# A change to a kernel

A Trainium2 kernel in raw Bass. Each change is traced through the code before it is run; then its result is given, and at the end why.

## The inputs

From the reference program:

~~~python
kernel_name = 'mk_decoder_postln_d2_seqx_r8_660d67'
~~~

The reference program's inputs, by name, type and shape:

~~~text
x: float32 [4, 256, 256]
ctx_512: float32 [4, 256, 64]
L0_attn_Wq: float32 [256, 256]
L0_attn_Wk: float32 [64, 256]
L0_attn_Wv: float32 [64, 256]
L0_attn_memory: float32 [64, 64]
L0_attn_memory_norm: float32 [64, 1]
L0_attn_memory_weight: float32 [1]
L0_xattn_Wq: float32 [64, 64]
L0_xattn_Wk: float32 [64, 64]
L0_xattn_gamma_raw: float32 []
L0_ffn_w_gate: float32 [256, 8]
L0_ffn_wi_0: float32 [8, 256, 128]
L0_ffn_wi_1: float32 [8, 256, 128]
L0_ffn_wo: float32 [8, 128, 256]
L1_attn_rms1_w: float32 [256]
L1_attn_rms2_w: float32 [256]
L1_attn_Wq: float32 [256, 1536]
L1_attn_Wk: float32 [256, 1536]
L1_attn_Wv: float32 [256, 3072]
L1_attn_Wa: float32 [256, 32]
L1_attn_Wb: float32 [256, 32]
L1_attn_Wg: float32 [256, 3072]
L1_attn_dt_bias: float32 [32]
L1_attn_A_log: float32 [32]
L1_attn_conv_q_w: float32 [1536, 4]
L1_attn_conv_k_w: float32 [1536, 4]
L1_attn_conv_v_w: float32 [3072, 4]
L1_attn_gnorm_w: float32 [96]
L1_attn_Wo: float32 [3072, 256]
L1_attn_W1: float32 [256, 704]
L1_attn_W3: float32 [256, 704]
L1_attn_W2: float32 [704, 256]
L1_xattn_Wq: float32 [256, 256]
L1_xattn_Wkv_expand: float32 [512, 64]
L1_xattn_Wout: float32 [256, 256]
L1_ffn_router_w: float32 [8, 256]
L1_ffn_shared_gate: float32 [176, 256]
L1_ffn_shared_up: float32 [176, 256]
L1_ffn_shared_down: float32 [256, 176]
L1_ffn_w_gate: float32 [8, 176, 256]
L1_ffn_w_up: float32 [8, 176, 256]
L1_ffn_w_down: float32 [8, 256, 176]
~~~

## The kernel

This version passes the check below. Parts that the changes do not touch are left out, as marked.

~~~python
import numpy as np
import concourse.bass as bass
from concourse import mybir
from contextlib import ExitStack
F32 = mybir.dt.float32
BF16 = mybir.dt.bfloat16
ALU = mybir.AluOpType
ACT = mybir.ActivationFunctionType
AX = mybir.AxisListType
P = 128
B, S, D = 4, 256, 256
N = B * S
NT = N // P
ST = S // P
DC = D // P
DCTX = 64
LN_EPS = 1e-5
class Steps:
    def __init__(self, eng, sem, passed):
        self.eng, self.sem, self.passed, self.base, self.k = eng, sem, passed, 0, 0
    def done(self, ins):
        ins.then_inc(self.sem, 1)
        self.k += 1
    def wait(self, alone=False, behind=0):
        self.eng.wait_ge(self.sem, self.base + self.k - behind)
        if alone:
            self.eng.sem_inc(self.passed, 1)
    def enter(self, i, per):
        self.before, self.per = self.base + self.k, per
# ... lines 30 to 33 left out
def build(nc, A, out, stages=6, start=0):
    ctx = ExitStack()
    with ctx:
        def sb(name, shape, dt=F32):
            return ctx.enter_context(nc.sbuf_tensor(name, shape, dt))
        def sem(name):
            return ctx.enter_context(nc.semaphore(name))
# ... lines 41 to 45 left out
        def wk(name, shape, dt=F32):
            n = int(np.prod(shape[1:]))
            words = -(-n // (2 if dt == BF16 else 1))
            words += words % 2
            ap = arena[0:shape[0], arena_at[0]:arena_at[0] + words]
            arena_at[0] += words
            assert arena_at[0] <= ARENA, (name, arena_at[0])
            ap = (ap.bitcast(BF16) if dt == BF16 else ap)[:, 0:n]
            dims = " ".join(f"d{i}" for i in range(1, len(shape)))
            return ap.rearrange(f"p ({dims}) -> p {dims}", **{f"d{i}": shape[i] for i in range(1, len(shape))})
        ps = ctx.enter_context(nc.psum_tensor("ps", [P, 8, 512], F32))
        bank = [ps[:, i, :] for i in range(8)]
# ... lines 58 to 60 left out
        res = sb("res", [P, NT, D])
        ident = sb("ident", [P, P])
        ident_bf = sb("ident_bf", [P, P], BF16)
        stats = sb("stats", [P, NT, 6])
        mv = sb("mv", [P, NT, 2])
        rstd = sb("rstd", [P, NT])
        dve_steps = sem("dve_steps")
        pool_steps = sem("pool_steps")
        act_steps = sem("act_steps")
        dve_passed = sem("dve_passed")
        pool_passed = sem("pool_passed")
        x_loaded = sem("x_loaded")
        consts_ready = sem("consts_ready")
        var_ready = sem("var_ready")
        rstd_ready = sem("rstd_ready")
        ln_done = sem("ln_done")
# ... lines 77 to 89 stand in the diff
            dve.tensor_scalar(rstd[:, :], mv[:, :, 1], LN_EPS, None, ALU.add).then_inc(var_ready, 1)
            dve.wait_ge(rstd_ready, layer)
            st.done(dve.reciprocal(rstd[:, :], rstd[:, :]))
            st.wait()
            for t in range(NT):
                dve.tensor_scalar(x_tok[:, t, :], res[:, t, :], mv[:, t, 0:1], rstd[:, t:t + 1],
                                  ALU.subtract, ALU.mult).then_inc(ln_done, 1)
        def rstd_act(act, layer):
            act.wait_ge(var_ready, layer)
            act.activation(rstd[:, :], rstd[:, :], ACT.Sqrt).then_inc(rstd_ready, 1)
        def transpose_x_pe(pe, layer):
            for half in range(2):
                for c in range(DC):
                    for j in range(4):
                        t = 4 * half + j
                        if c == 0:
                            pe.wait_ge(ln_done, NT * layer + t + 1)
# ... lines 107 to 109 left out
        def store_xT_act(act, turn, reorder):
            n = 0
            for half in range(2):
                for c in range(DC):
# ... lines 114 to 119 left out
                    act.activation(dst, src, ACT.Copy).then_inc(xT_ready, 1)
# ... lines 121 to 405 left out
        def attn0_act(act):
# ... lines 407 to 409 left out
            def store_q(t):
                act.wait_ge(a0_proj, PROJ[f"q{t}"])
                act.activation(a0_qtok[:, t, :], bank[6][:, 0:QW], ACT.Copy).then_inc(a0_act_stored, 1)
# ... lines 413 to 427 left out
            for n in range(2 * QC):
                act.wait_ge(a0_proj, PROJ[f"qA{n}"])
                act.activation(a0_qA[:, n % QC, (n // QC) * 512:(n // QC + 1) * 512], bank[1 + n][:, :], ACT.Copy)\
# ... lines 431 to 438 left out
            def queries(x):
# ... lines 440 to 442 left out
                act.activation(a0_qm[:, x % 2, :], bank[SB + q_slot[x] % TB][:, 0:S], ACT.Copy).then_inc(a0_probs, 1)
            def ctx_sigmoids():
                act.wait_ge(x1_loaded, 32)
                act.activation(x1_g[:, 1:2], x1_g[:, 0:1], ACT.Sigmoid).then_inc(x1_gamma, 1)
                act.wait_ge(x1_sim_ready, B)
                act.activation(x1_sig[:, :, :, :].rearrange("p b a n -> p (b a n)"),
                               x1_sim[:, :, :, :].rearrange("p b a n -> p (b a n)"), ACT.Sigmoid).then_inc(x1_sig_ready, 1)
            def adjacency_T(b):
                act.wait_ge(a0_scores_T, a_slot[b] + 1)
                act.wait_ge(x1_gamma, 2)
                act.activation(x1_sim[:, b, :, :].rearrange("p a n -> p (a n)"), bank[SB + a_slot[b] % TB][:, :],
                               ACT.Copy, scale=x1_g[:, 2:3]).then_inc(a0_probs, 1)
            for h in range(STEPS0):
                if h == 2:
                    ctx_sigmoids()
                for x in outputs_at(h):
# ... lines 459 to 461 left out
                    act.activation(a0_oT[:, :], bank[7][:, 0:S], ACT.Copy).then_inc(a0_oT_ready, 1)
# ... lines 463 to 469 left out
        def attn0_pool(pool):
# ... lines 471 to 477 left out
            st.done(pool.tensor_tensor(res[:, :, :], res[:, :, :], x_tok[:, :, :], ALU.add))
            st.wait()
            def add_adjacency(b):
                both, flat = x1_sim[:, b, :, :], "p a n -> p (a n)"
                pool.wait_ge(a0_probs, a_slot[b] + 1)
                pool.tensor_tensor(x1_sig[:, b, :, :].rearrange(flat), x1_sig[:, b, :, :].rearrange(flat),
                                   x1_g[:, 2:3].to_broadcast([P, ST * S]), ALU.mult).then_inc(x1_scaled, 1)
                pool.wait_ge(x1_scaled, b + 1)
                pool.tensor_tensor(both.rearrange(flat), both.rearrange(flat), x1_sig[:, b, :, :].rearrange(flat),
                                   ALU.add).then_inc(x1_summed, 1)
            sums = {x: b for b in range(B) for x in range(len(CHUNKS))
                    if last_head[x] + TLAG + 2 >= ADJ_STEP[b] + 1 and (x == 0 or last_head[x - 1] + TLAG + 2 < ADJ_STEP[b] + 1)}
            for x, (b, c, nh) in enumerate(CHUNKS):
# ... lines 491 to 493 left out
                for a in range(ST):
                    out_t = res[:, b * ST + a, :].rearrange("p (g n) -> p g n", g=NQ)\
                        [:, :, c * HC * DH:(c * HC + nh) * DH]
                    ins = pool.tensor_tensor(out_t, out_t, a0_o[:, x % 2, a * NQ:(a + 1) * NQ, 0:nh * DH], ALU.add)
                ins.then_inc(a0_o_added, 1)
        MH = DH + 1
        def attn0_dve(dve):
# ... lines 501 to 503 left out
            st.done(dve.tensor_scalar(a0_w[:, 2:3], a0_w[:, 1:2], 1.0, None, ALU.add))
# ... lines 505 to 507 left out
            st.done(dve.tensor_scalar(a0_w[:, 3:4], a0_w[:, 2:3], -1.0, 1.0, ALU.mult, ALU.add))
            def store_qk(b, at):
# ... lines 510 to 512 left out
                dve.tensor_copy(x1_qk[:, b % 2, :], bank[at][0:DCTX, :]).then_inc(x1_qk_ready, 1)
            def store_sim(b, at):
                dve.wait_ge(x1_scores, b + 1)
                dve.tensor_scalar(x1_sim[:, b, :, :].rearrange("p a n -> p (a n)"), bank[at][:, :], X1_SCALE, None,
# ... lines 517 to 528 left out
            def drop_top(n):
                top, src = top_of(n)
                if n % ROUNDS == ROUNDS - 1:
                    dve.sem_inc(x1_steps, 1)
# ... lines 533 to 549 left out
            def store_k(half):
                dve.wait_ge(a0_proj, PROJ[f"k0{half}"])
                for hl in range(HC):
                    ins = dve.tensor_scalar(a0_km[:, hl, half * 512:(half + 1) * 512], bank[half][:, :],
                                            a0_kscale[:, hl:hl + 1], a0_kone[:, hl:hl + 1], ALU.mult, ALU.add)
# ... lines 555 to 590 left out
            def elu():
                dve.wait_ge(a0_exp, 2)
                st.done(dve.tensor_scalar(a0_neg[:, :, :], a0_qA[:, :, :], 0.0, -1.0, ALU.max, ALU.add))
                st.wait()
                dve.tensor_tensor(a0_elu[:, :, :], a0_elu[:, :, :], a0_neg[:, :, :], ALU.add).then_inc(a0_elu_ready, 1)
            def memory_part(t):
# ... lines 597 to 602 left out
                dve.tensor_tensor(res[:, t, :].rearrange("p (g n) -> p g n", n=DKV), dots[:, :, 0:DKV],
                                  a0_den[:, t, :].unsqueeze(2).to_broadcast([P, NQ, DKV]), ALU.mult)\
                    .then_inc(a0_mem_read, 1)
            def norm(x):
# ... lines 607 to 614 left out
                dve.tensor_tensor(a0_o[:, x % 2, :, 0:nh * DH].rearrange("p a (h d) -> p a h d", d=DH),
                                  o[:, :, :, 0:DH],
                                  a0_ri[:, x % 2, :, 0:nh].unsqueeze(3).to_broadcast([P, ST * NQ, nh, DH]),
                                  ALU.mult).then_inc(a0_max, 1)
            for h in range(STEPS0):
# ... lines 620 to 643 left out
                if h == 3:
                    dve.wait_ge(x1_gamma, 1)
                    dve.tensor_scalar(x1_g[:, 2:3], x1_g[:, 1:2], 0.5, None, ALU.mult)
                    dve.tensor_scalar(x1_g[:, 3:4], x1_g[:, 1:2], -1.0, 2.0, ALU.mult, ALU.add).then_inc(x1_gamma, 1)
            dve.wait_ge(a0_o_added, len(CHUNKS))
        def xattn0_dve(dve):
            st_ = chains["dve"]
            dve.wait_ge(x1_summed, B)
            dve.wait_ge(ln_done, 2 * NT)
# ... lines 653 to 660 left out
        E, DFF = 8, 128
# ... lines 662 to 669 left out
        def choose_two_dve(dve):
# ... lines 671 to 681 left out
            dve.sem_inc(rt_shifted, 1)
# ... lines 683 to 729 left out
        def moe0_stream(sp):
            with sp.Fori(0, E // 2) as e2:
                for i in range(2):
# ... lines 733 to 738 left out
                    sp.dma_start(m2_wo[i][:, :].unsqueeze(1),
                                 A["m2_wo"].rearrange("e p n -> p e n")[:, bass.ds(e, 1), :]).then_inc(m2_w[i], 16)
        def moe0_pe(pe):
            pe.sem_inc(m2_down, 8)
# ... lines 743 to 749 left out
            with pe.Fori(0, E // 2) as e2:
                for i in range(2):
                    e = e2 * 2 + i
                    def up(half):
                        pe.wait_ge(m2_hidden, e * 2 + half + 1)
                        for j in range(2):
                            for c in range(DC):
                                ins = pe.matmul(bank[2 * half + j][:, :], m2_wi[j][i][:, c, :],
                                                x_T[:, c, half * 512:(half + 1) * 512],
                                                start=(c == 0), stop=(c == DC - 1))
                        ins.then_inc(m2_up, 1)
                    def down(half):
                        pe.wait_ge(m2_hidden, e * 2 + half + 3)
                        for pair in range(2):
                            pe.wait_ge(m2_added, e * 4 + half * 2 + pair + 1)
                            for j in range(2):
                                ins = pe.matmul(bank[4 + 2 * half + pair][:, j * D:(j + 1) * D],
                                                m2_hid[half][:, (2 * pair + j) * P:(2 * pair + j + 1) * P],
                                                m2_wo[i][:, :], start=True, stop=True)
                            ins.then_inc(m2_down, 1)
# ... lines 770 to 781 left out
        def moe0_dve(dve):
            st = chains["dve"]
            dve.sem_inc(m2_hidden, 2)
            dve.sem_inc(m2_added, 4)
# ... lines 786 to 807 left out
            dve.wait_ge(m2_added, E * 4 + 4)
        arena_at[0] = 0
        H, DK, DV = 32, 48, 96
        HG, CK, NC, NB = 4, 64, 4, 2
# ... lines 812 to 917 left out
        def at(name, i):
            n, per = nth[name]
            return i * per + n
        def after(eng, name, i):
            if 0 <= i < NI:
                eng.wait_ge(G[name], at(name, i))
# ... lines 924 to 942 left out
        def rms_act(act, time, src):
# ... lines 944 to 946 left out
            for t in range(NT):
                if time == 0:
                    act.wait_ge(ln_done, NT * GDN_AT + t + 1)
# ... lines 950 to 955 left out
            for half in range(2):
                for c in range(DC):
# ... lines 958 to 963 left out
                    act.activation(dst, src_, ACT.Copy, scale=g3_rms[:, time, c:c + 1]).then_inc(rms_T, 1)
        def rms_dve(dve, time, src):
            st = chains["dve"]
            dve.wait_ge(rms_sum, NT * (time + 1))
            dve.tensor_scalar(g3_ms[:, :], g3_ms[:, :], 1.0 / D, 1e-5, ALU.mult, ALU.add).then_inc(rms_ms, 1)
# ... lines 969 to 995 left out
        def gdn_stream(sp):
# ... lines 997 to 1005 left out
            sp.wait_ge(ln_done, NT * (GDN_AT + 1))
# ... lines 1007 to 1031 left out
        def gdn_pe(pe):
# ... lines 1033 to 1328 left out
            for n in range(2 * FC):
                ic, half = n // 2, n % 2
# ... lines 1331 to 1350 left out
        def gdn_act(act):
# ... lines 1352 to 1366 left out
            for s in range(NI + 2):
# ... lines 1368 to 1370 left out
                def spread(name, x, y, m, w):
# ... lines 1372 to 1374 left out
                    act.activation(y[:, m, :, :], p, ACT.Copy, scale=g3_cw[:, hg, w + m, CS - 1:CS]).then_inc(G[name], 1)
# ... lines 1376 to 1419 left out
                def evict(src, name, dst):
                    after(act, src, j)
                    p = bank[2] if src[0] == "d" else bank[3]
                    act.activation(dst.rearrange("p h v -> p (h v)"), p[:, 0:GV], ACT.Copy).then_inc(G[name], 1)
                def gate(c):
                    after(act, f"g{c}", j)
                    act.activation(gt[:, c * HG:(c + 1) * HG, :].rearrange("p h v -> p (h v)"),
                                   bank_of(f"g{c}", j)[:, 0:GV], ACT.Silu).then_inc(G[f"gs{c}"], 1)
# ... lines 1428 to 1434 left out
                def keys(x):
# ... lines 1436 to 1439 left out
                    act.activation(kd[i % 2][:, 8 * x:8 * x + 8, :].rearrange("p u d -> p (u d)"),
                                   bank_of(f"tkk{x}", i)[:, :], ACT.Copy).then_inc(G[f"kd{x}"], 1)
# ... lines 1442 to 1527 left out
        def gdn_pool(pool):
# ... lines 1529 to 1531 left out
            pool.tensor_copy(x_tok[:, :, :], res[:, :, :]).then_inc(x_moved, 1)
# ... lines 1533 to 1536 left out
            pool.sem_inc(g3_cleared, 1)
# ... lines 1538 to 1547 left out
            for s in range(NI + 2):
                i, j, k = s, s - 1, s - 2
                front, back, outp = i < NI, 0 <= j < NI, 0 <= k < NI
                def decay_state(c):
                    hg, bp = j // 2, j % 2
                    after(pool, "S0" if c == 1 else "Sa1", j)
                    pool.tensor_tensor(Sd[:, :, :, :], St[:, :, :, :],
                                       egB[:, :, NC * bp + c, 2 * hg:2 * hg + 2].unsqueeze(3)
                                       .to_broadcast([P, NB, 2, DV]), ALU.mult).then_inc(G[f"Sd{c}"], 1)
# ... lines 1557 to 1580 left out
                def scale_keys():
                    after(pool, "cc", i)
                    after(pool, "kd1", i)
                    pool.tensor_tensor(kd[i % 2][:, :, :], kd[i % 2][:, :, :],
                                       cd[:, :].unsqueeze(2).to_broadcast([P, U, KP]), ALU.mult).then_inc(G["kdc"], 1)
# ... lines 1586 to 1590 left out
                def pairs():
# ... lines 1592 to 1599 left out
                    pool.tensor_tensor(W_c[:, :, :], W_c[:, :, :], ident_blk[:, :].unsqueeze(1).to_broadcast([P, U, BLK]),
                                       ALU.add).then_inc(G["T1"], 1)
# ... lines 1602 to 1626 left out
        def gdn_dve(dve):
# ... lines 1628 to 1641 left out
            dve.tensor_scalar(g3_t2[:, :, :], g3_t2[:, :, :], 1.0, None, ALU.add).then_inc(t3_one, 1)
# ... lines 1643 to 1653 left out
            for s in range(NI + 2):
                i, j, k = s, s - 1, s - 2
                front, back, outp = i < NI, 0 <= j < NI, 0 <= k < NI
                def conv(name, x, y, w, m, tap):
                    after(dve, f"c{name}{m}{tap - 1}" if tap else f"x{name}{m}", i)
                    dve.scalar_tensor_tensor(y[:, m, :, :], x[:, m, :, tap:tap + S], g3_cw[:, i // 2, w + m, tap:tap + 1],
                                             y[:, m, :, :], ALU.mult, ALU.add).then_inc(G[f"c{name}{m}{tap}"], 1)
# ... lines 1661 to 1678 left out
                def key_factors():
# ... lines 1680 to 1693 left out
                    dve.tensor_tensor(by_chunk(cd[:, :]), by_chunk(cc[:, :]),
                                      tabs[:, 3, NC * bp:NC * bp + NC, HG * hg:HG * hg + HG], ALU.mult)\
                        .then_inc(G["cc"], 1)
                def query_factors():
                    after(dve, "sqq1", i)
                    after(dve, "ms", i - 2)
                    st_.done(dve.tensor_reduce(ssq[i % 2][:, :], sqq[:, :, :], AX.X, ALU.add))
                    st_.wait()
                    dve.tensor_scalar(ssq[i % 2][:, :], ssq[i % 2][:, :], 1e-6, 1e-5 * DK, ALU.add, ALU.mult)\
# ... lines 1703 to 1707 left out
                def mask(n):
                    after(dve, f"y{n}", j)
                    dve.tensor_tensor(Yc[:, :, :], bank[0][:, 0:U * 16].rearrange("p (u n) -> p u n", u=U),
                                      y_mask[:, n, :].unsqueeze(1).to_broadcast([P, U, 16]), ALU.mult)\
# ... lines 1712 to 1722 left out
                def values(c):
# ... lines 1724 to 1727 left out
                    dve.tensor_tensor(R[:, c * HG:(c + 1) * HG, :],
                                      bank_of(f"tv{c}", j)[:, 0:GV].rearrange("p (h v) -> p h v", h=HG),
                                      irk[:, c * HG:(c + 1) * HG].unsqueeze(2).to_broadcast([P, HG, DV]), ALU.mult)\
# ... lines 1731 to 1735 left out
                def growth(c):
                    hg, bp = j // 2, j % 2
                    return tabs[:, 2, NC * bp + c, HG * hg:HG * hg + HG].rearrange("p (m hh) -> p hh m", hh=2)\
                        .unsqueeze(3).to_broadcast([P, 2, 2, DV])
# ... lines 1740 to 1750 left out
                def add_state(c):
# ... lines 1752 to 1754 left out
                    dve.tensor_tensor(St[:, :, :, :].rearrange("p b m v -> p b (m v)"),
                                      Sd[:, :, :, :].rearrange("p b m v -> p b (m v)"), ps[:, 0:2, 0:2 * DV], ALU.add)\
                        .then_inc(G[f"Sa{c}"], 1)
                def add_output(c):
# ... lines 1759 to 1761 left out
                    dve.tensor_tensor(Xc, Xc, bank[3][:, 0:GV].rearrange("p (h v) -> p h v", h=HG), ALU.add)\
# ... lines 1763 to 1782 left out
                def add_result(x):
                    after(dve, f"ou{x}", k)
                    t = NC * (k % 2) + 2 * x
                    if k >= 2:
                        after(dve, f"res{x}", k - 2)
                    dst = res[:, t:t + 2, :].rearrange("p t n -> p (t n)")
                    dve.tensor_tensor(dst, dst, bank_of(f"ou{x}", k)[:, :], ALU.add).then_inc(G[f"res{x}"], 1)
# ... lines 1790 to 1880 left out
            rms_dve(dve, 1, res)
            dve.wait_ge(rms_tok, 2 * NT)
            for half in range(2):
                st_.done(dve.tensor_tensor(x_tok[:, 4 * half:4 * half + 4, :], x_tok[:, 4 * half:4 * half + 4, :],
                                           res[:, 4 * half:4 * half + 4, :], ALU.add))
            for n in range(2 * FC):
                ic, half = n // 2, n % 2
                w_ = min(P, FF - ic * P)
                dve.wait_ge(f3_silu, n + 1)
                dve.tensor_tensor(f3_hid[0:w_, ic, half * 512:(half + 1) * 512], f3_act[n % 2][0:w_, :],
                                  bank[2 * (n % 2) + 1][0:w_, :], ALU.mult).then_inc(f3_hidden, 1)
            st_.wait()
            for n in range(4):
                dve.wait_ge(f3_down, n + 1)
                ins = dve.tensor_tensor(res[:, 2 * n:2 * n + 2, :].rearrange("p t n -> p (t n)"), bank[4 + n][:, :],
                                        x_tok[:, 2 * n:2 * n + 2, :].rearrange("p t n -> p (t n)"), ALU.add)
            st_.done(ins)
            st_.wait()
        def constants3_pool(pool):
# ... lines 1900 to 1911 left out
            for b in range(NB):
# ... lines 1913 to 1929 left out
            pool.sem_inc(g3_masks, 1)
# ... lines 1931 to 2019 left out
        def xattn1_pe(pe):
# ... lines 2021 to 2036 left out
            def scores(h):
                b, c = CH4[h]
                for u in units4_of(h):
# ... lines 2040 to 2042 left out
                    pe.matmul(s_bank[:, 0:PW], ident_bf[:, :], causal_bf[:, :], start=True, stop=False)
# ... lines 2044 to 2059 left out
            def scores_T(group):
                for u in group:
                    pe.wait_ge(x4_probs, max(q4_slot[u // XG], t4_slot[u] - XTB) + 1)
                    t_bank = bank[XB + t4_slot[u] % XTB]
                    pe.matmul(t_bank[:, 0:PW], ident_bf[:, :], causalT_bf[:, :], start=True, stop=False)
# ... lines 2065 to 2121 left out
        def xattn1_act(act):
            act.wait_ge(x4_cleared, 1)
            for n in range(0, 4, 2):
                act.wait_ge(x4_proj, 8 + n + 1)
                act.activation(x4_vx[:, 2 * n:2 * n + 2, :, 0:XD],
                               bank[n][:, :].rearrange("p (t h d) -> p t h d", t=2, h=XH), ACT.Copy)\
                    .then_inc(x4_act_stored, 1)
            for n in range(0, 4, 2):
                act.wait_ge(x4_proj, 12 + n + 1)
                act.activation(x4_qtok[:, 2 * n:2 * n + 2, :].rearrange("p t (h d) -> p t h d", d=XR)[:, :, :, 0:XD],
                               bank[4 + n][:, :].rearrange("p (t h d) -> p t h d", t=2, d=XD), ACT.Copy)\
                    .then_inc(x4_act_stored, 1)
            for n in range(0, 8, 2):
                act.wait_ge(x4_proj, 16 + n + 1)
                act.activation(x4_qA[:, n % 4, n // 4 * 512:(n // 4 + 1) * 512], bank[n][:, :], ACT.Copy)\
                    .then_inc(x4_act_stored, 1)
            for h in range(STEPS4):
                for x in chunk4(h - XLAG - 2):
# ... lines 2140 to 2142 left out
                    act.activation(x4_oT[:, :], bank[7][:, 0:S], ACT.Copy).then_inc(x4_oT_ready, 1)
                for x in chunk4(h - 1):
# ... lines 2145 to 2147 left out
                    act.activation(x4_qm[:, x % 3, :], bank[XB + q4_slot[x] % XTB][:, 0:S], ACT.Copy)\
# ... lines 2149 to 2156 left out
            for n in range(4):
                act.wait_ge(x4_of_blocks, n + 1)
                act.activation(x4_of[:, n % 2, (n // 2) * 512:(n // 2 + 1) * 512]
                               .rearrange("p (k b t) -> p b k t", k=4, b=2),
                               bank[n][:, :].rearrange("p (b k t) -> p b k t", k=4, b=2), ACT.Copy)\
# ... lines 2162 to 2169 left out
        def xattn1_dve(dve):
# ... lines 2171 to 2193 left out
            def norm(x):
# ... lines 2195 to 2201 left out
                dve.tensor_tensor(x4_o[:, b * ST:(b + 1) * ST, XG * c:XG * c + XG, :], o[:, :, :, 0:XD],
                                  x4_ri[:, x % 2, :, :].unsqueeze(3).to_broadcast([P, ST, XG, XD]), ALU.mult)\
# ... lines 2204 to 2209 left out
            for n in range(4):
                dve.wait_ge(x4_result, n + 1)
                ins = dve.tensor_tensor(res[:, 2 * n:2 * n + 2, :].rearrange("p t n -> p (t n)"), bank[4 + n][:, :],
                                        x_tok[:, 2 * n:2 * n + 2, :].rearrange("p t n -> p (t n)"), ALU.add)
# ... lines 2214 to 2216 left out
        IW = 176
        IC = 2
        IP = IW // IC
        m5_router = sb("m5_router", [P, DC, E])
        m5_sh = sb("m5_sh", [P, 2, DC, IW])
        m5_shd = sb("m5_shd", [IP, IC, D])
        m5_words = 2 * 2 * DC * IW + 2 * IC * D + E * DC * IW + E * IC * D // 2
        arena_at[0] = ARENA - 2 * DC * FF - m5_words
        m5_stage = [wk(f"m5_stage{i}", [P, 2, DC, IW]) for i in range(2)]
        m5_staged = [wk(f"m5_staged{i}", [IP, IC, D]) for i in range(2)]
        m5_gu = wk("m5_gu", [P, E, 2 * DC * IW], BF16)
        m5_dn = wk("m5_dn", [IP, E, IC * D], BF16)
# ... lines 2229 to 2245 stand in the diff
        m5_logits = sem("m5_logits")
        m5_logits_read = sem("m5_logits_read")
        m5_s_up = sem("m5_s_up")
        m5_s_sig = sem("m5_s_sig")
        m5_s_hid = sem("m5_s_hid")
        m5_s_down = sem("m5_s_down")
        m5_s_added = sem("m5_s_added")
        m5_up = sem("m5_up")
        m5_ge = sem("m5_ge")
        m5_sg = sem("m5_sg")
        m5_ue = sem("m5_ue")
        m5_he = sem("m5_he")
        m5_down = sem("m5_down")
        m5_de = sem("m5_de")
        m5_mul = sem("m5_mul")
        m5_acc = sem("m5_acc")
        def moe1_sync(sp):
            for dst, src in ((m5_router[:, :, :], A["m5_routerT"].rearrange("(c p) n -> p c n", p=P)),
                             (m5_sh[:, 0, :, :], A["m5_sgT"].rearrange("(c p) n -> p c n", p=P)),
                             (m5_sh[:, 1, :, :], A["m5_suT"].rearrange("(c p) n -> p c n", p=P)),
                             (m5_shd[:, :, :], A["m5_sdT"].rearrange("(c p) n -> p c n", p=IP))):
                sp.dma_start(dst, src).then_inc(m5_loaded, 16)
        def moe1_stream(sp):
            with sp.Fori(0, E // 2) as e2:
                for i in range(2):
                    e = e2 * 2 + i
                    sp.wait_ge(m5_cast, e + 1)
                    for j, name in enumerate(("m5_wgT", "m5_wuT")):
                        sp.dma_start(m5_stage[i][:, j, :, :].unsqueeze(1),
                                     A[name].rearrange("e (c p) n -> p e c n", p=P)[:, bass.ds(e, 1), :, :])\
                            .then_inc(m5_arrived[i], 16)
                    sp.dma_start(m5_staged[i][:, :, :].unsqueeze(1),
                                 A["m5_wdT"].rearrange("e (c p) n -> p e c n", p=IP)[:, bass.ds(e, 1), :, :])\
                        .then_inc(m5_arrived[i], 16)
        def moe1_cast_pool(pool):
            pool.sem_inc(m5_cast, 2)
            with pool.Fori(0, E // 2) as e2:
                for i in range(2):
                    e = e2 * 2 + i
                    pool.wait_ge(m5_arrived[i], (e2 + 1) * 48)
                    pool.sem_inc(pool_passed, 1)
                    pool.tensor_copy(m5_gu[:, bass.ds(e, 1), :].rearrange("p a n -> p (a n)"),
                                     m5_stage[i][:, :, :, :].rearrange("p j c n -> p (j c n)"))
                    pool.tensor_copy(m5_dn[:, bass.ds(e, 1), :].rearrange("p a n -> p (a n)"),
                                     m5_staged[i][:, :, :].rearrange("p c n -> p (c n)")).then_inc(m5_cast, 1)
        def moe1_pe(pe):
            pe.wait_ge(m5_loaded, 64)
            for t in range(NT):
                for c in range(DC):
                    ins = pe.matmul(bank[4][:, t * E:(t + 1) * E], x_T[:, c, t * P:(t + 1) * P], m5_router[:, c, :],
                                    start=(c == 0), stop=(c == DC - 1))
            ins.then_inc(m5_logits, 1)
            for u in range(4):
                half, ic = u // 2, u % 2
                if u >= 2:
                    pe.wait_ge(m5_s_hid, u - 1)
                for j in range(2):
                    for c in range(DC):
                        ins = pe.matmul(bank[2 * (u % 2) + j][0:IP, :], m5_sh[:, j, c, ic * IP:(ic + 1) * IP],
                                        x_T[:, c, half * 512:(half + 1) * 512], start=(c == 0), stop=(c == DC - 1))
                ins.then_inc(m5_s_up, 1)
            pe.wait_ge(m5_logits_read, 1)
            for q in range(4):
                half = q // 2
                pe.wait_ge(m5_s_hid, 2 * half + 2)
                for j in range(2):
                    t = 2 * (q % 2) + j
                    for ic in range(IC):
# ... lines 2314 to 2346 stand in the diff
            for u in range(4):
                if u >= 2:
# ... lines 2349 to 2367 stand in the diff
            dve.tensor_copy(rt_logits[:, :, :].rearrange("p t e -> p (t e)"), bank[4][:, 0:NT * E])\
                .then_inc(m5_logits_read, 1)
            dve.wait_ge(m5_logits_read, 1)
# ... lines 2371 to 2378 stand in the diff
                dve.tensor_tensor(m5_hid[half][:, ic, :], m5_sig[u % 2][:, :], bank[2 * (u % 2) + 1][0:IP, :],
                                  ALU.mult).then_inc(m5_s_hid, 1)
            for q in range(4):
                dve.wait_ge(m5_s_down, q + 1)
                dve.scalar_tensor_tensor(res[:, 2 * q:2 * q + 2, :].rearrange("p t n -> p (t n)"),
# ... lines 2384 to 2418 stand in the diff
            st.wait()
            pool.affine_select(ident[:, :], ident[:, :], pattern=[[-1, P]], compare_op=ALU.not_equal, fill=1.0,
                               base=0, channel_multiplier=1).then_inc(consts_ready, 1)
            st.done(pool.memset(a0_kscale[:, :], SCALE0))
            st.done(pool.memset(a0_kone[:, :], 0.0))
            st.wait()
            for g in range(NQ):
                r = slice(GR * g, GR * g + GR)
# ... lines 2427 to 2436 left out
            pool.sem_inc(a0_masks, 1)
        def constants4_pool(pool):
# ... lines 2439 to 2453 left out
            st.done(pool.tensor_copy(ident_bf[:, :], ident[:, :]))
# ... lines 2455 to 2457 left out
            for at in (0, S):
                st.done(pool.tensor_copy(causal_bf[:, at:at + P], causal_f[:, 0, :]))
                st.done(pool.tensor_copy(causalT_bf[:, at:at + P], causal_f[:, 1, :]))
            st.wait()
            pool.sem_inc(x4_causal, 1)
        causal_f = sb("causal_f", [P, 2, P])
        out_sent = sem("out_sent")
        block = ctx.enter_context(nc.Block())
        none = lambda eng: None
        LAYERS = [
            (attn0_sync, none, attn0_pe, attn0_act, attn0_dve, attn0_pool),
            (none, none, none, none, xattn0_dve, none),
# ... lines 2470 to 2476 stand in the diff
        def _(sp):
            sp.dma_start(x_tok[:, :, :], A["x"].rearrange("b (h p) d -> p (b h) d", p=P)).then_inc(x_loaded, 16)
            sp.dma_start(ctx_T[:, :], A["ctx_T"]).then_inc(x_loaded, 16)
            for layer in LAYERS:
                layer[0](sp)
# ... lines 2482 to 2489 stand in the diff
        @block.gpsimd
        def _(pool):
            chains["pool"] = Steps(pool, pool_steps, pool_passed)
            constants_pool(pool)
            constants4_pool(pool)
            constants3_pool(pool)
            for n, layer in enumerate(LAYERS):
                layer[5](pool)
# ... lines 2498 to 2500 left out
        def _(act):
            for n, layer in enumerate(LAYERS):
# ... lines 2503 to 2508 left out
                layer[3](act)
                if n == GDN_AT:
                    x4_keys_act(act, 0)
                rstd_act(act, n + 1)
        @block.vector
        def _(dve):
            chains["dve"] = Steps(dve, dve_steps, dve_passed)
            dve.wait_ge(x_loaded, 32)
# ... lines 2517 to 2523 stand in the diff
            for n, layer in enumerate(LAYERS):
                if n == GDN_AT + 1:
                    x4_keys_pe(pe)
                if n not in NO_XT:
                    turn = n - sum(m < n for m in NO_XT)
                    transpose_x_pe(pe, n)
                    if n == GDN_AT + 1:
                        x4_values_pe(pe)
                    pe.wait_ge(xT_ready, 4 * (turn + 1))
                layer[2](pe)
def layouts(inputs):
# ... lines 2535 to 2537 left out
    for at, name in ((0, "k"), (2, "q")):
        w_, cw_ = a["L1_attn_W" + name].reshape(D, 8, 2, 2, 48), a[f"L1_attn_conv_{name}_w"].reshape(8, 2, 2, 48, 4)
        for hh in range(2):
            kqv[:, :, at:at + 2, 64 * hh:64 * hh + 48] = w_[:, :, :, hh, :].transpose(1, 0, 2, 3)
            cw[:, at:at + 2, 64 * hh:64 * hh + 48, :] = cw_[:, :, hh, :, :]
# ... lines 2543 to 2588 left out
~~~

## The check

Each version is built for the chip and then run in the instruction-level simulator with its race detector on. The run must end, and the outputs must be finite and agree with the reference within bounds. A version can fail by a data race, a semaphore race, a deadlock, NaN or inf, wrong values, a read of memory that it has not written, or a refusal by the build. The simulator fills memory that was never written with NaN and refuses most reads of bytes that still belong to an earlier tile.

## Change 1, to the kernel above

~~~diff
--- before.py
+++ after.py
@@ -77,13 +77,13 @@
         xT_blocks = sem("xT_blocks")
         xT_ready = sem("xT_ready")
         chains = {}
-        def layer_norm_dve(dve, layer):
+        def layer_norm_dve(dve, layer, first=0):
             st = chains["dve"]
-            for t in range(NT):
+            for t in range(first, NT):
                 ins = dve.bn_stats(stats[:, t, :], res[:, t, :])
             st.done(ins)
             st.wait()
-            for t in range(NT):
+            for t in range(first, NT):
                 ins = dve.bn_aggr(mv[:, t, :], stats[:, t, :])
             st.done(ins)
             st.wait()
@@ -2229,17 +2229,20 @@
         m5_end, arena_at[0] = arena_at[0], 0
         assert m5_end <= ARENA - 2 * DC * FF
         m5_xT = wk("m5_xT", [P, DC, N], BF16)
-        m5_comb = wk("m5_comb", [P, NT, E])
         m5_comb_bf = wk("m5_comb_bf", [P, NT, E], BF16)
         m5_sig = [wk(f"m5_sig{i}", [IP, 512]) for i in range(2)]
         m5_hid = [wk(f"m5_hid{i}", [IP, IC, 512]) for i in range(2)]
         m5_geb = [wk(f"m5_geb{i}", [IP, 512], BF16) for i in range(2)]
-        m5_ueb = [wk(f"m5_ueb{i}", [IP, 512], BF16) for i in range(2)]
-        m5_sgb = [wk(f"m5_sgb{i}", [IP, 512], BF16) for i in range(2)]
+        m5_ueb = [wk(f"m5_ueb{i}", [IP, 512], BF16) for i in range(3)]
+        m5_sgb = [wk(f"m5_sgb{i}", [IP, 512], BF16) for i in range(3)]
         m5_heb = [wk(f"m5_heb{i}", [IP, IC, 512], BF16) for i in range(2)]
         m5_deb = [wk(f"m5_deb{i}", [P, 2, D], BF16) for i in range(4)]
         m5_prod = [wk(f"m5_prod{i}", [P, 2, D], BF16) for i in range(4)]
+        M5_LAG, M5_PARTS = 3, 4 * E
+        def m5_part(n):
+            return n // (2 * E), n % (2 * E) // 2, n % 2
         m5_loaded = sem("m5_loaded")
+        m5_sum = sem("m5_sum")
         m5_arrived = [sem(f"m5_arrived{i}") for i in range(2)]
         m5_cast = sem("m5_cast")
         m5_xT_ready = sem("m5_xT_ready")
@@ -2314,33 +2317,52 @@
                         ins = pe.matmul(bank[4 + q][:, j * D:(j + 1) * D], m5_hid[half][:, ic, t * P:(t + 1) * P],
                                         m5_shd[:, ic, :], start=(ic == 0), stop=(ic == IC - 1))
                 ins.then_inc(m5_s_down, 1)
-            pe.wait_ge(m5_s_added, 4)
             pe.wait_ge(m5_cast, E + 2)
             pe.wait_ge(m5_xT_ready, 1)
-            pe.sem_inc(m5_down, 4)
-            with pe.Fori(0, E) as e:
-                for u in range(4):
-                    half, ic = u // 2, u % 2
-                    pe.wait_ge(m5_he, e * 4 + u + 1)
-                    for j in range(2):
-                        for c in range(DC):
-                            ins = pe.matmul(bank[2 * (u % 2) + j][0:IP, :],
-                                            m5_gu[:, bass.ds(e, 1), (j * DC + c) * IW + ic * IP:
-                                                  (j * DC + c) * IW + (ic + 1) * IP].rearrange("p a n -> p (a n)"),
-                                            m5_xT[:, c, half * 512:(half + 1) * 512],
-                                            start=(c == 0), stop=(c == DC - 1))
-                    ins.then_inc(m5_up, 1)
-                for q in range(4):
-                    half = q // 2
-                    pe.wait_ge(m5_he, e * 4 + 2 * half + 4)
-                    pe.wait_ge(m5_de, e * 4 + q + 1)
-                    for j in range(2):
-                        t = 2 * (q % 2) + j
-                        for ic in range(IC):
-                            ins = pe.matmul(bank[4 + q][:, j * D:(j + 1) * D], m5_heb[half][:, ic, t * P:(t + 1) * P],
-                                            m5_dn[:, bass.ds(e, 1), ic * D:(ic + 1) * D]
-                                            .rearrange("p a n -> p (a n)"), start=(ic == 0), stop=(ic == IC - 1))
-                    ins.then_inc(m5_down, 1)
+            def up(n):
+                half, e, ic = m5_part(n)
+                if n >= 2:
+                    pe.wait_ge(m5_ge, n - 1)
+                    pe.wait_ge(m5_ue, n - 1)
+                else:
+                    pe.wait_ge(m5_s_hid, n + 3)
+                for j in range(2):
+                    for c in range(DC):
+                        at = (j * DC + c) * IW + ic * IP
+                        ins = pe.matmul(bank[2 * (n % 2) + j][0:IP, :], m5_gu[:, e, at:at + IP],
+                                        m5_xT[:, c, half * 512:(half + 1) * 512], start=(c == 0), stop=(c == DC - 1))
+                ins.then_inc(m5_up, 1)
+            def down(n):
+                half, e, q = m5_part(n)
+                pe.wait_ge(m5_he, n // 2 * 2 + 2)
+                if n >= 2:
+                    pe.wait_ge(m5_de, n - 1)
+                else:
+                    pe.wait_ge(m5_s_added, n + 1)
+                for j in range(2):
+                    t = 2 * q + j
+                    for ic in range(IC):
+                        ins = pe.matmul(bank[4 + q][:, j * D:(j + 1) * D], m5_heb[e % 2][:, ic, t * P:(t + 1) * P],
+                                        m5_dn[:, e, ic * D:(ic + 1) * D], start=(ic == 0), stop=(ic == IC - 1))
+                ins.then_inc(m5_down, 1)
+            def accumulate(n):
+                half, e, q = m5_part(n)
+                pe.wait_ge(m5_mul, n + 1)
+                if n == 0:
+                    pe.wait_ge(m5_s_added, 4)
+                if half and e == 0:
+                    pe.wait_ge(m5_sum, q + 1)
+                pe.matmul(bank[6 + q][:, :], ident_bf[:, :], m5_prod[n % 4][:, :, :].rearrange("p a n -> p (a n)"),
+                          start=(e == 0), stop=(e == E - 1)).then_inc(m5_acc, 1)
+            for s in range(M5_PARTS + M5_LAG + 4):
+                if s < M5_PARTS:
+                    up(s)
+                if 0 <= s - M5_LAG < M5_PARTS:
+                    down(s - M5_LAG)
+                if 0 <= s - M5_LAG - 3 < 2 * E:
+                    accumulate(s - M5_LAG - 3)
+                if 2 * E <= s - M5_LAG - 4:
+                    accumulate(s - M5_LAG - 4)
         def moe1_act(act):
             act.activation(m5_xT[:, :, :], x_T[:, :, :], ACT.Copy).then_inc(m5_xT_ready, 1)
             exp_logits_act(act, rt_time["moe1"])
@@ -2349,19 +2371,26 @@
                     act.wait_ge(m5_s_hid, u - 1)
                 act.wait_ge(m5_s_up, u + 1)
                 act.activation(m5_sig[u % 2][:, :], bank[2 * (u % 2)][0:IP, :], ACT.Sigmoid).then_inc(m5_s_sig, 1)
-            act.sem_inc(m5_de, 4)
-            with act.Fori(0, E) as e:
-                for u in range(4):
-                    act.wait_ge(m5_up, e * 4 + u + 1)
-                    act.activation(m5_geb[u % 2][:, :], bank[2 * (u % 2)][0:IP, :], ACT.Copy).then_inc(m5_ge, 1)
-                    act.wait_ge(m5_he, e * 4 + u + 1)
-                    act.wait_ge(m5_ge, e * 4 + u + 1)
-                    act.activation(m5_sgb[u % 2][:, :], m5_geb[u % 2][:, :], ACT.Sigmoid).then_inc(m5_sg, 1)
-                for q in range(4):
-                    act.wait_ge(m5_mul, e * 4 + q + 1)
-                    act.wait_ge(m5_down, e * 4 + q + 5)
-                    act.activation(m5_deb[q][:, :, :].rearrange("p a n -> p (a n)"), bank[4 + q][:, :], ACT.Copy)\
-                        .then_inc(m5_de, 1)
+            def gate(n):
+                act.wait_ge(m5_up, n + 1)
+                if n >= 2:
+                    act.wait_ge(m5_sg, n - 1)
+                act.activation(m5_geb[n % 2][:, :], bank[2 * (n % 2)][0:IP, :], ACT.Copy).then_inc(m5_ge, 1)
+                if n >= 3:
+                    act.wait_ge(m5_he, n - 2)
+                act.wait_ge(m5_ge, n + 1)
+                act.activation(m5_sgb[n % 3][:, :], m5_geb[n % 2][:, :], ACT.Sigmoid).then_inc(m5_sg, 1)
+            def evict(n):
+                act.wait_ge(m5_down, n + 1)
+                if n >= 4:
+                    act.wait_ge(m5_mul, n - 3)
+                act.activation(m5_deb[n % 4][:, :, :].rearrange("p a n -> p (a n)"), bank[4 + n % 2][:, :], ACT.Copy)\
+                    .then_inc(m5_de, 1)
+            for s in range(M5_PARTS + M5_LAG):
+                if s < M5_PARTS:
+                    gate(s)
+                if s >= M5_LAG:
+                    evict(s - M5_LAG)
         def moe1_dve(dve):
             st = chains["dve"]
             dve.wait_ge(m5_logits, 1)
@@ -2371,8 +2400,6 @@
             choose_two_dve(dve)
             weights_dve(dve, rt_time["moe1"], chosen_only=False)
             st.done(dve.tensor_copy(m5_comb_bf[:, :, :], rt_w[:, :, :]))
-            st.wait()
-            st.done(dve.tensor_copy(m5_comb[:, :, :], m5_comb_bf[:, :, :]))
             for u in range(4):
                 half, ic = u // 2, u % 2
                 dve.wait_ge(m5_s_sig, u + 1)
@@ -2384,35 +2411,57 @@
                                          x_tok[:, 2 * q:2 * q + 2, :].rearrange("p t n -> p (t n)"), 2.0,
                                          bank[4 + q][:, :], ALU.mult, ALU.add).then_inc(m5_s_added, 1)
             st.wait()
-            dve.sem_inc(m5_he, 2)
-            dve.sem_inc(m5_mul, 4)
-            with dve.Fori(0, E) as e:
-                for u in range(4):
-                    half, ic = u // 2, u % 2
-                    dve.wait_ge(m5_up, e * 4 + u + 1)
-                    dve.tensor_copy(m5_ueb[u % 2][:, :], bank[2 * (u % 2) + 1][0:IP, :]).then_inc(m5_ue, 1)
-                    dve.wait_ge(m5_down, e * 4 + half * 2 + 2)
-                    dve.wait_ge(m5_sg, e * 4 + u + 1)
-                    dve.wait_ge(m5_ue, e * 4 + u + 1)
-                    dve.tensor_tensor(m5_heb[half][:, ic, :], m5_sgb[u % 2][:, :], m5_ueb[u % 2][:, :], ALU.mult)\
-                        .then_inc(m5_he, 1)
-                for q in range(4):
-                    dve.wait_ge(m5_acc, e * 4 + q + 1)
-                    dve.wait_ge(m5_de, e * 4 + q + 5)
-                    for j in range(2):
-                        ins = dve.tensor_scalar(m5_prod[q][:, j, :], m5_deb[q][:, j, :],
-                                                m5_comb[:, 2 * q + j, bass.ds(e, 1)], None, ALU.mult)
-                    ins.then_inc(m5_mul, 1)
-            dve.wait_ge(m5_acc, E * 4 + 4)
-        def moe1_pool(pool):
-            pool.wait_ge(m5_s_added, 4)
-            pool.sem_inc(m5_acc, 4)
-            with pool.Fori(0, E) as e:
-                for q in range(4):
-                    pool.wait_ge(m5_acc, e * 4 + q + 1)
-                    pool.wait_ge(m5_mul, e * 4 + q + 5)
-                    pool.tensor_tensor(res[:, 2 * q:2 * q + 2, :], res[:, 2 * q:2 * q + 2, :], m5_prod[q][:, :, :],
-                                       ALU.add).then_inc(m5_acc, 1)
+            def store_up(n):
+                dve.wait_ge(m5_up, n + 1)
+                if n >= 3:
+                    dve.wait_ge(m5_he, n - 2)
+                dve.tensor_copy(m5_ueb[n % 3][:, :], bank[2 * (n % 2) + 1][0:IP, :]).then_inc(m5_ue, 1)
+            def hidden(n):
+                half, e, ic = m5_part(n)
+                if n >= 4:
+                    dve.wait_ge(m5_down, n // 2 * 2 - 2)
+                dve.wait_ge(m5_sg, n + 1)
+                dve.wait_ge(m5_ue, n + 1)
+                dve.tensor_tensor(m5_heb[e % 2][:, ic, :], m5_sgb[n % 3][:, :], m5_ueb[n % 3][:, :], ALU.mult)\
+                    .then_inc(m5_he, 1)
+            def weigh(n):
+                half, e, q = m5_part(n)
+                t = 4 * half + 2 * q
+                dve.wait_ge(m5_de, n + 1)
+                if n >= 4:
+                    dve.wait_ge(m5_acc, n - 3)
+                dve.tensor_tensor(m5_prod[n % 4][:, :, :], m5_deb[n % 4][:, :, :],
+                                  m5_comb_bf[:, t:t + 2, e:e + 1].to_broadcast([P, 2, D]), ALU.mult)\
+                    .then_inc(m5_mul, 1)
+            def add_experts(half):
+                for q in range(2):
+                    t = 4 * half + 2 * q
+                    dve.wait_ge(m5_acc, 2 * E * half + 2 * E - 1 + q)
+                    dve.tensor_tensor(res[:, t:t + 2, :].rearrange("p t n -> p (t n)"), bank[6 + q][:, :],
+                                      res[:, t:t + 2, :].rearrange("p t n -> p (t n)"), ALU.add).then_inc(m5_sum, 1)
+            FIRST = 2 * E + M5_LAG + 3
+            for s in range(M5_PARTS + M5_LAG + 1):
+                if s < M5_PARTS:
+                    store_up(s)
+                if 1 <= s <= M5_PARTS:
+                    hidden(s - 1)
+                if s >= M5_LAG + 1:
+                    weigh(s - M5_LAG - 1)
+                if s == FIRST:
+                    add_experts(0)
+                if FIRST < s <= FIRST + NT // 2:
+                    t = s - FIRST - 1
+                    dve.wait_ge(m5_sum, t // 2 + 1)
+                    ins = dve.bn_stats(stats[:, t, :], res[:, t, :])
+                if s == FIRST + NT // 2:
+                    st.done(ins)
+                if s == FIRST + NT // 2 + 1:
+                    st.wait()
+                    for t in range(NT // 2):
+                        ins = dve.bn_aggr(mv[:, t, :], stats[:, t, :])
+                    st.done(ins)
+            add_experts(1)
+            dve.wait_ge(m5_sum, 4)
         def constants_pool(pool):
             st = chains["pool"]
             st.done(pool.memset(ident[:, :], 0.0))
@@ -2470,7 +2519,7 @@
             (moe0_sync, moe0_stream, moe0_pe, moe0_act, moe0_dve, none),
             (gdn_sync, gdn_stream, gdn_pe, gdn_act, gdn_dve, gdn_pool),
             (xattn1_sync, none, xattn1_pe, xattn1_act, xattn1_dve, xattn1_pool),
-            (moe1_sync, none, moe1_pe, moe1_act, moe1_dve, moe1_pool),
+            (moe1_sync, none, moe1_pe, moe1_act, moe1_dve, none),
         ][start:stages]
         rt_time = {"moe1": 1 + (start <= 2)}
         @block.sync
@@ -2482,8 +2531,8 @@
             for layer in LAYERS:
                 layer[1](sp)
             moe1_stream(sp)
-            sp.wait_ge(ln_done, NT * (len(LAYERS) + 1))
             for b in range(B):
+                sp.wait_ge(ln_done, NT * len(LAYERS) + NC * (b // NB + 1))
                 r = slice(CK * (b % NB), CK * (b % NB) + CK)
                 sp.dma_start(out[b].rearrange("(c t) d -> t c d", t=CK), x_tok[r, b // NB * NC:(b // NB + 1) * NC, :])                    .then_inc(out_sent, 16)
             sp.wait_ge(out_sent, 16 * B)
@@ -2517,7 +2566,7 @@
             dve.sem_inc(ln_done, NT)
             for n, layer in enumerate(LAYERS):
                 layer[4](dve)
-                layer_norm_dve(dve, n + 1)
+                layer_norm_dve(dve, n + 1, first=NT // 2 if layer[4] is moe1_dve else 0)
         @block.tensor
         def _(pe):
             pe.wait_ge(consts_ready, 1)
~~~

### Trace

1. The hunks in order.
 - `layer_norm_dve` gains `first`, which limits `bn_stats` and `bn_aggr` to tiles first..7. It touches `stats` and `mv`.
 - Buffers: `m5_comb` goes, `m5_ueb` and `m5_sgb` get three slots each, and `M5_LAG`, `M5_PARTS`, `m5_part` and semaphore `m5_sum` are new.
 - PE: the `Fori` becomes a static pipeline of `up` (banks 0-3), `down` (banks 4, 5) and `accumulate` (banks 6, 7).
 - ACT: `gate` and `evict`.
 - DVE: the fp32 `m5_comb` copy goes; `store_up`, `hidden`, `weigh`, `add_experts` and early statistics are added.
 - Pool: `moe1_pool` is removed from `LAYERS`.
 - SP: the output DMAs wait per half. DVE: the layer norm call passes `first`.

2. Space. The low m5 words are 1024 (xT) + 32 + 1024 (sig) + 2048 (hid) + 512 (geb) + 768 + 768 + 1024 (heb) + 1024 + 1024 = 9248. The old total was 8800, so growth is 448 words, or 1792 bytes. `ARENA` and `FF` are defined in lines left out, so the limit cannot be formed. The shifted top now covers words up to 9248. Its occupant `m5_prod` is first written by `weigh(0)`, after the previous layer's result has passed through the layer norm and `x_T`. One semaphore is added; the total cannot be counted.

3. Index map. `m5_part(n)`: n=0 gives (0,0,0), n=15 gives (0,7,1), n=16 gives (1,0,0), n=31 gives (1,7,1). Since 16/2 is even, the parity of e equals the parity of n//2, so `m5_heb[e % 2]` keeps alternating over the half boundary.

4. Banks 0-3. `up(n)` waits `m5_ge` and `m5_ue` at n-1, which means parts 0..n-2 have been read; part n-2 used the same banks. n=0 waits `m5_s_hid` 3, and shared unit u=2 was the last user of banks 0 and 1. ACT's read of bank 0 for u=2 precedes it through `dve.wait_ge(m5_s_sig, u + 1)`. n=1 waits 4. Closed.

5. Banks 4 and 5. `down(0)` waits `m5_s_added` 1 and `down(1)` waits 2, matching `bank[4 + q]` in the shared sum. `down(n)` waits `m5_de` n-1, so evict n-2 of the same bank is done. The two column groups j run one after the other, each closed before the next `start`; per the Trainium skill's PSUM page, `first_mm` clears bits and not data, so j=1 leaves the j=0 result intact.

6. Banks 6 and 7. Does an open accumulation group share its bank with another? Bank 6+q receives only `accumulate`, with `start=(e == 0)` and `stop=(e == E - 1)`, so there is one group per bank and half. `accumulate(0)` waits `m5_s_added` 4, which covers the old reads of both banks. `add_experts(0)` waits `m5_acc` 15 for q=0 (n=14 done) and 16 for q=1 (n=15). `accumulate(16)` waits `m5_sum` 1 and `accumulate(17)` waits 2. While DVE reads bank 6, PE may write bank 7, a different bank. Half 1 waits 31 and 32. Closed.

7. SBUF slots.
 - `m5_geb[n % 2]`: reader n-2 is the sigmoid; `m5_sg` n-1.
 - `m5_sgb[n % 3]` and `m5_ueb[n % 3]`: reader `hidden(n-3)`; `m5_he` n-2.
 - `m5_heb`: for n=4 the readers are downs 0 and 1; `m5_down` 4//2*2-2 = 2. For n=16 it is 14, covering downs 12 and 13 of e=6. For n=31 it is 28.
 - `m5_deb[n % 4]`: `m5_mul` n-3 covers `weigh(n-4)`.
 - `m5_prod[n % 4]`: `m5_acc` n-3 covers `accumulate(n-4)`.
 - `down(n)` reads both ic halves: `m5_he` n//2*2+2 is 2 at n=0 and n=1, and 32 at n=31.
 Every count matches its slot depth.

8. Could the pipeline deadlock? At PE step s, `down(s-3)` needs at most `hidden(s-2)`, which is in DVE step s-1, and that needs `up(s-1)` and `gate(s-2)`. DVE `hidden(s-1)` needs at most `down(s-4)`, in PE step s-1. `weigh(s-4)` needs `evict(s-4)`, in ACT step s-1, which needs PE step s-1. `evict(s-3)` needs `weigh(s-7)`, long before. `accumulate(s-6)` needs `weigh(s-6)`, in DVE step s-2. `accumulate` runs 0..15 at s=6..21, then 16..31 at s=23..38; the loop ends at 38, so none is lost. No cycle there.

9. The boundary. DVE step 22 runs `store_up(22)`, `hidden(21)`, `weigh(18)` (acc 15), then `add_experts(0)` (acc 16). PE supplies 16 at step 21, needing `m5_mul` 16 from DVE step 19. PE step 23 holds `accumulate(16)`, which needs `m5_sum` 1 from DVE step 22. DVE step 24 `weigh(20)` needs acc 17, from PE step 23. `down(20)` in that step needs `m5_he` 22, and `hidden(21)` was issued in DVE step 22 before the add. No cycle.

10. `res` is read by `add_experts` after the DVE `scalar_tensor_tensor` wrote it. No direct DVE wait on `m5_s_added` is printed. The wait on `m5_acc` 15 follows `accumulate(0)`, which sits behind PE's wait for `m5_s_added` 4, so the order is transitive. Removing Pool also removes the only other printed writer of `res` here.

11. `m5_comb_bf` comes from `st.done(dve.tensor_copy(...))`. The immediate `st.wait()` is deleted with its fp32 reader, but the later `st.wait()` after the shared loop stays and precedes `weigh(0)`. The operand `[P,2,1]` broadcasts to `[P,2,D]`; for n=31, t=6, e=7 is in range. Both SBUF inputs start at partition 0. The numbers are the same bf16 weights, and the sum is now fp32 in PSUM through an exact identity.

12. `ident_bf` is `[P,P]` bf16 from `constants4_pool`, used by the preceding layer's PE code, so it is written. The output is 512 fp32 columns, one bank. `m5_gu` and `m5_dn` are all cast once `m5_cast` reaches 2+8 = 10, matching `E + 2`.

13. Early statistics. FIRST = 22; `bn_stats` for t=0..3 run at s=23..26 with `m5_sum` 1, 1, 2, 2. At s=26 the increment goes on the t=3 instruction, in the same step. At s=27 `st.wait()` precedes `bn_aggr` 0..3 and a second `done`. The loop reaches s=35, so both steps occur. The Trainium skill's GPSIMD-independent statement on the TensorE page calls the VectorE queue strict FIFO, and the wait rests on the last instruction. `layer_norm_dve` with first=4 then waits the cumulative count before reading all of `mv`. `dve.wait_ge(m5_sum, 4)` orders its `res` reads.

14. Output. `ln_done` starts at 8 and stands at 8L before the last norm. b=0,1 wait 8L+4 and read tiles 0..3; b=2,3 wait 8L+8 and read 4..7. The increments come from DVE in tile order, and DVE's later writes go to other tiles. Nothing overlaps.

15. Forecast: no fault remains in the printed lines. The riskiest new access is the reuse of banks 6 and 7 for half 1 while DVE reads half 0, closed by `pe.wait_ge(m5_sum, q + 1)`. The residual doubt is the arena limit and semaphore total in lines left out. The version is expected to pass.

Verdict before the run: it passes the check (chance of passing: 87 in 100).

### Result

The version passed the check. It also gave the right result on a Trainium2 chip.

## Why change 1 passed

A near version deadlocked:

~~~text
DeadlockException: Deadlock detected!
simulate(): machine quiescent with 7 timeline(s) still parked — deadlock:
  Core 0: DVE waits for PE, PE waits for DVE.
  The program has branches, so an instruction said to be still to come may never run.
  Core 0: DVE is stuck at I-8266 (EventSemaphore, just before kernel.py:2416): m5_up (Sem222) is 23 and must be >= 24. PE I-26239 (Matmult, kernel.py:2332) would add 1, but comes 5 instructions after I-26233, where PE is stuck; 8 more instructions would add to it.
[cut]
~~~

From that version to this one:

~~~diff
--- before.py
+++ after.py
@@ -2355,11 +2355,13 @@
                 pe.matmul(bank[6 + q][:, :], ident_bf[:, :], m5_prod[n % 4][:, :, :].rearrange("p a n -> p (a n)"),
                           start=(e == 0), stop=(e == E - 1)).then_inc(m5_acc, 1)
-            for s in range(M5_PARTS + M5_LAG + 3):
+            for s in range(M5_PARTS + M5_LAG + 4):
                 if s < M5_PARTS:
                     up(s)
                 if 0 <= s - M5_LAG < M5_PARTS:
                     down(s - M5_LAG)
-                if 0 <= s - M5_LAG - 3:
+                if 0 <= s - M5_LAG - 3 < 2 * E:
                     accumulate(s - M5_LAG - 3)
+                if 2 * E <= s - M5_LAG - 4:
+                    accumulate(s - M5_LAG - 4)
         def moe1_act(act):
             act.activation(m5_xT[:, :, :], x_T[:, :, :], ACT.Copy).then_inc(m5_xT_ready, 1)
@@ -2438,5 +2440,5 @@
                     dve.tensor_tensor(res[:, t:t + 2, :].rearrange("p t n -> p (t n)"), bank[6 + q][:, :],
                                       res[:, t:t + 2, :].rearrange("p t n -> p (t n)"), ALU.add).then_inc(m5_sum, 1)
-            FIRST = 2 * E + M5_LAG + 4
+            FIRST = 2 * E + M5_LAG + 3
             for s in range(M5_PARTS + M5_LAG + 1):
                 if s < M5_PARTS:
~~~

The easiest place to break was the handover of banks 6 and 7 between halves. `accumulate(16)` must wait for `pe.wait_ge(m5_sum, q + 1)`. PE runs in order, so every later `up` queues behind that wait.

In the near version `accumulate(16)` came at PE step 16+6 = 22, while `FIRST` was 16+3+4 = 23. DVE therefore had to pass `store_up(23)`, which needs `m5_up` 24, before `add_experts(0)`. PE had issued `up(0)` to `up(22)`, which gives 23, and `up(23)` lay behind the wait. The message shows exactly 23 against 24. Its "8 more instructions would add to it" fits `up(24)` to `up(31)`. The PE wait itself is cut from the message; likely it is `m5_sum` 1.

Now `accumulate(s - M5_LAG - 4)` puts part 16 at step 23, after `up(23)`, and `FIRST` 22 puts the sum after `store_up(22)`. The sum needs `m5_acc` 15 and 16, and parts 14 and 15 run at PE steps 20 and 21. By this count either shift alone breaks the cycle (not run).

The deciding rule comes from the code: a wait placed ahead of a producer in one engine's order must not depend on that producer. The message confirms it.

The trace in hindsight. Steps 8 and 9 decided it: they placed `add_experts(0)` in DVE step 22, its `m5_acc` 16 at PE step 21, and `accumulate(16)` at step 23 behind `up(23)`. Step 6 closed the bank reuse, and step 15 named the `m5_sum` wait as the riskiest place, which is likely the wait where the near version's PE stuck. The recounts agree: 8800 and 9248 words, `m5_heb` waits of 2, 14 and 28, accumulates at steps 6 to 21 and 23 to 38.

The result settles the open doubts of steps 2 and 15: the arena limit and the number of semaphores, both in left-out lines.

To carry over. When a static software pipeline is split into two accumulation phases with an evacuation between them, write down at which step each engine reaches the handover. Check that the consumer gets to the evacuation without needing anything the producer issues after its own handover wait.
